# A change to a kernel

A Trainium2 kernel in Tile for eight cores. Each change is traced through the code before it is run; then its result is given, and at the end why.

## The inputs

From the reference program:

~~~python
kernel_name = 'mk_vit_tower_d1_tok_img2048_r4_a6f3b7'
~~~

The reference program's inputs, by name, type and shape, before any split over the cores:

~~~text
x: bfloat16 [16, 192, 64, 2]
L0_tok_log_dt: bfloat16 [192]
L0_tok_B_ri: bfloat16 [192, 64, 2]
L0_tok_inv_A_real: bfloat16 [192, 64]
L0_tok_A_imag: bfloat16 [192, 64]
L0_attn_weight_qkv: bfloat16 [3072, 512]
L0_attn_weight_proj: bfloat16 [512, 2048]
L0_ffn_router_weight: bfloat16 [64, 512]
L0_ffn_router_bias: bfloat16 [64]
L0_ffn_expert_bias: bfloat16 [64, 512]
~~~

## The kernel

This version passes the check below.

~~~python
import math
from contextlib import ExitStack
import ml_dtypes
import numpy as np
from concourse import mybir
from concourse.libnrt import PhysicalAddress
from concourse.replica_groups import get_dma_mask_from_physical, logical_to_physical_core_id
from concourse.kernels.custom_comms.mesh import tile_mesh_alltoall_device, tile_mesh_allgather_device
F32 = mybir.dt.float32
I32 = mybir.dt.int32
I16 = mybir.dt.int16
BF16 = mybir.dt.bfloat16
ACT = mybir.ActivationFunctionType
ALU = mybir.AluOpType
AX = mybir.AxisListType
NCORE = 8
B, H, N, L = 16, 192, 64, 512
HL = H // NCORE
CB = B // NCORE
TOK = CB * H
NA = L // 128
NH, NKV, D = 16, 4, 128
E_ = 64
GROUPS = [list(range(8))]
TWO_PI = 2.0 * math.pi
SIN_SCALE = TWO_PI * (1.0 - 1e-6) / 65536.0
NEG = -1.0e30
EPS = 1e-5
def input_shard_spec():
    ax = ("core_a", "core_b", "hbm")
    return {
        "x": (None, ax, None, None),
        "L0_tok_log_dt": (ax,),
        "L0_tok_B_ri": (ax, None, None),
        "L0_tok_inv_A_real": (ax, None),
        "L0_tok_A_imag": (ax, None),
        "L0_attn_weight_qkv": (ax, None),
        "L0_attn_weight_proj": (None, ax),
    }
NW = HL * 128
NG = 2 * HL * NA
B1, B0 = 8, 16
HM = 16
NM = HM * (B1 + B0)
ND = (HL - HM) * 128
KF, KR = 100, 56
MAGIC = 12582912.0
MAGIC_TURN = MAGIC * 65536.0
def _route(arm):
    rank = arm.logical % NCORE
    phys = [logical_to_physical_core_id(arm.logical - rank + r, arm.node_id_4) for r in range(NCORE)]
    masks = [get_dma_mask_from_physical(p, phys[0]) for p in phys]
    return rank, PhysicalAddress.from_phys(phys[0], node_id=arm.node_id_4), masks
def _tables():
    bf = ml_dtypes.bfloat16
    df = np.zeros((KF, NW + NG), np.float32)
    dr = np.zeros((KR, NM + NG + ND), np.float32)
    for h in range(HL):
        for piece in range(3):
            row = 32 * piece + h
            df[row, NG + h * 128 : NG + (h + 1) * 128] = np.arange(128) - 64
            for g in range(2):
                o = g * HL * NA + h * NA
                df[row, o : o + NA] = 128.0 * np.arange(NA) + 64
        for piece in range(2):
            row = 32 * piece + h
            if h < HM:
                dr[row, h * B1 : (h + 1) * B1] = B0 * np.arange(B1)
                o = HM * B1 + h * B0
                dr[row, o : o + B0] = np.arange(B0)
            else:
                o = NM + NG + (h - HM) * 128
                dr[row, o : o + 128] = np.arange(128)
            for g in range(2):
                o = g * HL * NA + h * NA
                dr[row, NM + o : NM + o + NA] = 128.0 * np.arange(NA)
    df[96, NG:] = 1.0
    df[97, : HL * NA] = 1.0
    df[98, HL * NA : NG] = 1.0
    df[99, NG:] = 1.0
    off = np.zeros((128, 128), np.float32)
    q = 16384.0
    off[96, 0::2] = q
    off[97, 0::2], off[97, 1::2] = q, -q
    off[98, :] = 2 * q
    off[99] = MAGIC
    swap = np.zeros((128, 128), np.float32)
    swap[np.arange(128), np.arange(128) ^ 1] = 1.0
    ident = np.eye(128, dtype=np.float32)
    i = np.arange(128)
    mask0 = np.where(i[None, :] <= i[:, None], 0.0, NEG)
    mask1 = np.where(np.arange(64)[None, :] <= (i % 64)[:, None], 0.0, NEG)
    consts = np.concatenate([ident, off, swap, mask0, mask1], axis=1)
    return df.astype(bf), dr.astype(bf), consts.astype(bf)
def kernel(tc, ins, outs):
    nc = tc.nc
    out = outs[0]
    df_np, dr_np, consts_np = _tables()
    df_d = nc.inline_tensor(df_np)
    dr_d = nc.inline_tensor(dr_np)
    consts_d = nc.inline_tensor(consts_np)
    x, log_dt, B_ri = ins["x"], ins["L0_tok_log_dt"], ins["L0_tok_B_ri"]
    invA, A_im = ins["L0_tok_inv_A_real"], ins["L0_tok_A_imag"]
    wqkv, wproj = ins["L0_attn_weight_qkv"], ins["L0_attn_weight_proj"]
    wr, rb, eb = ins["L0_ffn_router_weight"], ins["L0_ffn_router_bias"], ins["L0_ffn_expert_bias"]
    V, G, A, T = nc.vector, nc.gpsimd, nc.scalar, nc.tensor
    with ExitStack() as st:
        const = st.enter_context(tc.tile_pool(name="const", bufs=1))
        big = st.enter_context(tc.tile_pool(name="big", bufs=1))
        psum = st.enter_context(tc.psum_pool(name="psum", bufs=1))
        ssm_cm = tc.tile_pool(name="ssm", bufs=1)
        ssm = ssm_cm.__enter__()
        def ps(shape, dt, tag, name):
            return psum.tile(shape, dt, tag=tag, bufs={"q": 2, "s": 4, "t": 1, "o": 1}[tag], name=name)
        aim_b = ssm.tile([HL, N], BF16, name="aim_b")
        inv_b = ssm.tile([HL, N], BF16, name="inv_b")
        ldt_b = ssm.tile([HL, 1], BF16, name="ldt_b")
        bri = ssm.tile([HL, N, 2], BF16, name="bri")
        cst = const.tile([128, 576], BF16, name="cst")
        df = ssm.tile([KF, NW + NG], BF16, name="df")
        dr = ssm.tile([KR, NM + NG + ND], BF16, name="dr")
        xin = ssm.tile([128, 3, N * 2], BF16, name="xin")
        wq_nat = ssm.tile([128, 3, 512], BF16, name="wq_nat")
        wp_nat = const.tile([128, 4, 256], BF16, name="wp_nat")
        wr_nat = const.tile([E_, 512], BF16, name="wr_nat")
        rb_t = const.tile([1, E_], BF16, name="rb_t")
        eb_t = const.tile([E_, 512], BF16, name="eb_t")
        nc.sync.dma_start(out=inv_b[:], in_=invA[:, :])
        A.dma_start(out=ldt_b[:], in_=log_dt[:].unsqueeze(1))
        nc.sync.dma_start(out=aim_b[:], in_=A_im[:, :])
        A.dma_start(out=cst[:, 0:256], in_=consts_d[:, 0:256])
        nc.sync.dma_start(out=wr_nat[:], in_=wr[:, :])
        nc.sync.dma_start(out=wq_nat[:], in_=wqkv[:, :].rearrange("(j p) f -> p j f", p=128))
        nc.sync.dma_start(out=dr[:], in_=dr_d[:, :])
        A.dma_start(out=bri[:], in_=B_ri[:, :, :])
        nc.sync.dma_start(out=df[:, 0:1216], in_=df_d[:, 0:1216])
        nc.sync.dma_start(
            out=xin[:],
            in_=x[:, :, :, :].rearrange("c h n r -> (c h) (n r)").rearrange("(j p) f -> p j f", p=128),
        )
        nc.sync.dma_start(out=df[:, 1216:], in_=df_d[:, 1216:])
        nc.sync.dma_start(out=cst[:, 256:], in_=consts_d[:, 256:])
        nc.sync.dma_start(out=wp_nat[:], in_=wproj[:, :].rearrange("(m p) e -> p m e", p=128))
        nc.sync.dma_start(out=rb_t[:], in_=rb[:].unsqueeze(0))
        nc.sync.dma_start(out=eb_t[:], in_=eb[:, :])
        ident = cst[:, 0:128]
        swap = cst[:, 256:384]
        mask0 = cst[:, 384:512]
        mask1 = cst[:, 512:576]
        epst = const.tile([128, 1], F32, name="epst")
        G.memset(epst[:], EPS)
        lr = ssm.tile([KR, 128], BF16, name="lr")
        G.memset(lr[:], 0.0)
        onesd = const.tile([128, 128], BF16, name="onesd")
        G.memset(onesd[:], 1.0 / L)
        ones = const.tile([1, 128], BF16, name="ones")
        G.memset(ones[:], 1.0)
        order = tc.manual_schedule(
            engines={mybir.EngineType.PE, mybir.EngineType.DVE, mybir.EngineType.Activation, mybir.EngineType.Pool}
        )
        order.__enter__()
        warm = ssm.tile([1, 1], F32, name="warm")
        A.activation(warm[:], epst[0:1], ACT.Exp)
        P2 = [HL, N, 2]
        def flat(t):
            return t.rearrange("h n r -> h (n r)")
        def two(ap):
            return ap.unsqueeze(2).broadcast_to(P2)
        dt = ssm.tile([HL, 1], F32, name="dt")
        A.activation(dt[:], ldt_b[:], ACT.Exp)
        eA = ssm.tile(P2, F32, name="eA")
        A.activation(eA[:], two(inv_b[:]), ACT.Exp)
        wrm = const.tile([E_, 1], F32, name="wrm")
        wrc = const.tile([E_, 512], BF16, name="wrc")
        A.activation(wrc[:], wr_nat[:], ACT.Copy, scale=-1.0 / L, accum_out=wrm[:])
        A.activation(wrc[:], wr_nat[:], ACT.Identity, bias=wrm[:])
        wsq = ssm.tile([128, 3], F32, name="wsq")
        wq_c = ssm.tile([128, 3, 512], BF16, name="wq_c")
        A.activation(wq_c[:, 0], wq_nat[:, 0], ACT.Copy, scale=1.0 / L, accum_out=wsq[:, 0:1])
        par = ssm.tile([HL, 5, N, 2], BF16, name="par")
        V.tensor_copy(par[:, 0], ldt_b[:].unsqueeze(2).broadcast_to(P2))
        V.tensor_copy(par[:, 1], two(inv_b[:]))
        V.tensor_copy(par[:, 2, :, 0], aim_b[:])
        V.tensor_scalar(par[:, 2, :, 1], aim_b[:], -1.0, None, op0=ALU.mult)
        lf = ssm.tile([128, 128], BF16, name="lf")
        V.tensor_copy(lf[:], cst[:, 128:256])
        f, fr, re = (ssm.tile(P2, F32, name=n) for n in ("f", "fr", "re"))
        V.tensor_scalar(re[:], eA[:], dt[:], -1.0, op0=ALU.mult, op1=ALU.mult)
        V.tensor_scalar(f[:], two(aim_b[:]), dt[:], 65536.0 / TWO_PI, op0=ALU.mult, op1=ALU.mult)
        rrem = ssm.tile(P2, F32, name="rrem")
        G.tensor_copy(lr[0:HL], flat(re[:]))
        G.tensor_tensor(flat(rrem[:]), flat(re[:]), lr[0:HL], op=ALU.subtract)
        G.tensor_copy(lr[32 : 32 + HL], flat(rrem[:]))
        G.tensor_copy(par[:, 3], two(bri[:, :, 0]))
        G.tensor_copy(par[:, 4, :, 0], bri[:, :, 1])
        G.tensor_scalar(par[:, 4, :, 1], bri[:, :, 1], -1.0, 1.0, op0=ALU.mult, op1=ALU.mult)
        V.tensor_scalar(fr[:], f[:], MAGIC_TURN, MAGIC_TURN, op0=ALU.add, op1=ALU.subtract)
        V.tensor_tensor(fr[:], f[:], fr[:], op=ALU.subtract)
        rem = fr
        for piece in range(3):
            view = lf[32 * piece : 32 * piece + HL, :]
            V.tensor_copy(view, flat(rem[:]))
            if piece < 2:
                nxt = ssm.tile(P2, F32, name=f"rem{piece}")
                V.tensor_tensor(flat(nxt[:]), flat(rem[:]), view, op=ALU.subtract)
                rem = nxt
        wqT = big.tile([128, 3, NCORE, NA, 128], BF16, name="wqT")
        rx = big.tile([128, NCORE, CB, NA, HL], BF16, name="rx")
        rr = big.tile([128, CB, NCORE, HL], BF16, name="rr")
        wpT = big.tile([128, NCORE, 2, 576], BF16, name="wpT")
        xch = tc.collective(replica_groups=GROUPS, shared_outs=[wqT[:], rx[:], rr[:], wpT[:]], sems=6)
        cc = xch.__enter__()
        def send(i, dst, src, **pattern):
            return i, cc.remote_dma_broadcast_einops(dst, src, remote_sem=cc.sems[i], **pattern)
        def receive(i, inc, dst):
            cc.wait_inc(cc.sems[i], inc, acquire=[dst])
        wq_mine = ssm.tile([128, 3, NA, 128], BF16, name="wq_mine")
        tps, got_wq = {}, []
        def wq_turn(j):
            tps[j] = ps([128, NA, 128], BF16, "ott"[j], "tp")
            for a in range(NA):
                T.transpose(tps[j][:, a], wq_c[:, j, a * 128 : (a + 1) * 128], ident)
        def wq_send(j):
            got_wq.append(
                send(
                    3 + j, wqT[:, j].rearrange("p r a e -> p r (a e)"), wq_mine[:, j].rearrange("p a e -> p (a e)"),
                    repeat="R p f -> S p R f",
                )
            )
        def centre(j):
            V.tensor_scalar(wq_c[:, j], wq_nat[:, j], wsq[:, j : j + 1], None, op0=ALU.subtract)
        prT = ps([128, 5, HL], BF16, "s", "prT")
        for j in range(5):
            T.transpose(prT[:, j], flat(par[:, j]), ident[:HL, :HL])
        wrT = const.tile([128, NA, E_], BF16, name="wrT")
        tp = ps([128, NA, E_], BF16, "t", "tp3")
        for a in range(NA):
            T.transpose(tp[:, a, :], wrc[:, a * 128 : (a + 1) * 128], ident[:E_, :E_])
        def small(name, k=1, dtp=F32):
            return ssm.tile([128, k, HL] if k > 1 else [128, HL], dtp, name=name)
        centre(0)
        dtT, eAT, pT = small("dtT"), small("eAT"), small("pT", 3)
        A.activation(dtT[:], prT[:, 0], ACT.Exp)
        A.activation(eAT[:], prT[:, 1], ACT.Exp)
        A.copy(wrT[:], tp[:])
        V.tensor_copy(pT[:], prT[:, 2:5])
        aimT, bT = pT[:, 0], pT[:, 1:3]
        yi = small("yi", 2, I32)
        reT = small("reT")
        V.tensor_tensor(reT[:], eAT[:], dtT[:], op=ALU.mult)
        V.scalar_tensor_tensor(yi[:, 0], aimT, 65536.0 / TWO_PI, dtT[:], op0=ALU.mult, op1=ALU.mult)
        V.scalar_tensor_tensor(yi[:, 1], aimT, 32768.0 / TWO_PI, dtT[:], op0=ALU.mult, op1=ALU.mult)
        th = small("th")
        A.activation(th[:], reT[:], ACT.Tanh, scale=-0.5)
        den, a2 = small("den"), small("a2")
        G.tensor_tensor(den[:], eAT[:], eAT[:], op=ALU.mult)
        G.tensor_tensor(a2[:], aimT, aimT, op=ALU.mult)
        G.tensor_tensor(den[:], den[:], a2[:], op=ALU.add)
        mm = ssm.tile([128, NM], F32, name="mm")
        gmag = ssm.tile([128, NG], F32, name="gmag")
        mag = ssm.tile([128, HL, B1, B0], BF16, name="mag")
        magf = mag[:].rearrange("p h b c -> p (h b c)")
        for o, n, dst in (
            (0, NM, mm[:]),
            (NM, NG, gmag[:]),
            (NM + NG, 512, magf[:, HM * 128 : HM * 128 + 512]),
            (NM + NG + 512, 512, magf[:, HM * 128 + 512 :]),
        ):
            pr = ps([128, 512], F32, "q", "pr")
            T.matmul(pr[:, :n], lr[:], dr[:, o : o + n], start=True, stop=True)
            A.activation(dst, pr[:, :n], ACT.Exp)
            if o == NM:
                wq_turn(0)
        m1 = mm[:, 0 : HM * B1].rearrange("p (h b) -> p h b", h=HM)
        m0 = mm[:, HM * B1 :].rearrange("p (h b) -> p h b", h=HM)
        def mag_outer(i):
            hs = slice(4 * i, 4 * i + 4)
            G.tensor_tensor(
                mag[:, hs],
                m1[:, hs].unsqueeze(3).broadcast_to([128, 4, B1, B0]),
                m0[:, hs].unsqueeze(2).broadcast_to([128, 4, B1, B0]),
                op=ALU.mult,
            )
        V.tensor_reduce(wsq[:, 1:3], wq_nat[:, 1:3], axis=AX.X, op=ALU.add)
        V.tensor_scalar(wsq[:, 1:3], wsq[:, 1:3], 1.0 / L, None, op0=ALU.mult)
        V.tensor_copy(wq_mine[:, 0], tps[0][:])
        def b2(ap):
            return ap.unsqueeze(1).broadcast_to([128, 2, HL])
        p, s2, t0, e1 = small("p"), small("s2"), small("t0"), small("e1", 2)
        ma, mb, bb, ab, qq = (small(n, 2) for n in ("ma", "mb", "bb", "ab", "qq"))
        V.tensor_scalar(p[:], th[:], 1.0, None, op0=ALU.add)
        V.scalar_tensor_tensor(den[:], th[:], 1.0, den[:], op0=ALU.subtract, op1=ALU.mult)
        V.reciprocal(den[:], den[:])
        V.scalar_tensor_tensor(bb[:], bT, 2.0, b2(den[:]), op0=ALU.mult, op1=ALU.mult)
        V.tensor_tensor(ma[:], bb[:], b2(eAT[:]), op=ALU.mult)
        V.tensor_tensor(mb[:], bb[:], b2(aimT), op=ALU.mult)
        V.tensor_tensor(ab[:, 0], ma[:, 0], mb[:, 1], op=ALU.subtract)
        V.tensor_tensor(ab[:, 1], mb[:, 0], ma[:, 1], op=ALU.add)
        mag_outer(0)
        mag_outer(1)
        wq_send(0)
        mag_outer(2)
        def low16(ap):
            return ap.bitcast(I16)[..., ::2]
        sn = ssm.tile([128, NW], BF16, name="sn")
        wst = ssm.tile([128, NW], BF16, name="wst")
        def phase(o, n):
            pf = ps([128, 512], F32, "s", "pf")
            T.matmul(pf[:, :n], lf[0:KF, :], df[:, o : o + n], start=True, stop=True)
            return pf
        pfs = {}
        def sine(i):
            pf = pfs.pop(i)
            A.activation(sn[:, i * 512 : (i + 1) * 512], low16(pf[:]), ACT.Sin, scale=SIN_SCALE)
        def weight(eng, i):
            s = slice(i * 512, (i + 1) * 512)
            eng.tensor_tensor(wst[:, s], magf[:, s], sn[:, s], op=ALU.mult)
        centre(1)
        centre(2)
        pfg = phase(0, NG)
        ti = ssm.tile([128, NG], I32, name="ti")
        V.tensor_copy(ti[:], pfg[:, :NG])
        A.preload_act_table(ACT.Sin)
        syh = small("syh", 2)
        A.activation(
            syh[:].rearrange("p k h -> p (k h)"),
            low16(yi[:].rearrange("p k h -> p (k h)")),
            ACT.Sin,
            scale=SIN_SCALE,
        )
        gsin = ssm.tile([128, NG], F32, name="gsin")
        A.activation(gsin[:], low16(ti[:]), ACT.Sin, scale=SIN_SCALE)
        for i in (0, 1):
            pfs[i] = phase(NG + i * 512, 512)
        wq_turn(1)
        sine(0)
        cT = [ssm.tile([128, B, HL], BF16, name=f"cs{r}") for r in range(2)]
        ct = ps([128, 3, 128], BF16, "o", "ct")
        for j in range(3):
            T.transpose(ct[:, j, :], xin[:, j], ident)
        pfs[2] = phase(NG + 2 * 512, 512)
        A.copy(wq_mine[:, 1], tps[1][:])
        A.copy(cT[0][:].rearrange("p c h -> p (c h)"), ct[:].rearrange("p j q -> p (j q)"))
        ct1 = ps([128, B, HL], F32, "o", "ct1")
        T.matmul(ct1[:], swap, cT[0][:], start=True, stop=True)
        wq_turn(2)
        for i in (3, 4, 5):
            pfs[i] = phase(NG + i * 512, 512)
        mag_outer(3)
        weight(G, 0)
        wq_send(1)
        sine(1)
        A.copy(cT[1][:], ct1[:])
        weight(G, 1)
        sine(2)
        A.copy(wq_mine[:, 2], tps[2][:])
        for i in (3, 4, 5):
            sine(i)
        sy, sh = syh[:, 0], syh[:, 1]
        V.scalar_tensor_tensor(s2[:], sh, 2.0, sh, op0=ALU.mult, op1=ALU.mult)
        V.tensor_tensor(e1[:, 1], p[:], sy, op=ALU.mult)
        V.tensor_tensor(t0[:], s2[:], p[:], op=ALU.mult)
        gs = ssm.tile([128, 2, HL, NA], F32, name="gs")
        V.tensor_tensor(gs[:].rearrange("p g h a -> p (g h a)"), gmag[:], gsin[:], op=ALU.mult)
        V.scalar_tensor_tensor(e1[:, 0], th[:], 2.0, t0[:], op0=ALU.mult, op1=ALU.subtract)
        V.tensor_tensor(ma[:], e1[:], b2(ab[:, 0]), op=ALU.mult)
        V.tensor_tensor(mb[:], e1[:], b2(ab[:, 1]), op=ALU.mult)
        V.tensor_tensor(qq[:, 0], ma[:, 0], mb[:, 1], op=ALU.subtract)
        V.tensor_tensor(qq[:, 1], mb[:, 0], ma[:, 1], op=ALU.add)
        xr = ssm.tile([128, 2, HL, NA], F32, name="xr")
        xi = ssm.tile([128, 2, HL, NA], F32, name="xi")
        g12 = ssm.tile([128, 2, HL, NA], F32, name="g12")
        for dst, k in ((xr, 0), (xi, 1)):
            V.tensor_tensor(
                dst[:],
                gs[:],
                qq[:, k].unsqueeze(1).unsqueeze(3).broadcast_to([128, 2, HL, NA]),
                op=ALU.mult,
            )
        V.tensor_tensor(g12[:, 0], xr[:, 0], xi[:, 1], op=ALU.add)
        V.tensor_tensor(g12[:, 1], xr[:, 1], xi[:, 0], op=ALU.subtract)
        u = ssm.tile([128, 2, HL, NA, B], BF16, name="u")
        def outer(eng, hg, r):
            hs = slice(hg * 8, hg * 8 + 8)
            cv = cT[r][:, :, hs].rearrange("p c h -> p h c").unsqueeze(2).broadcast_to([128, 8, NA, B])
            gv = g12[:, r, hs].unsqueeze(3).broadcast_to([128, 8, NA, B])
            eng.tensor_tensor(u[:, r, hs], cv, gv, op=ALU.mult)
        snd_h = big.tile([128, B, NA, HL], BF16, name="snd_h")
        snd_r = big.tile([128, B, HL], BF16, name="snd_r")
        sq = ssm.tile([128, 3, B, NA, 8], BF16, name="sq")
        def ssm_heads(hg, parts=1):
            n = 8 // parts
            for part in range(parts):
                kp = ps([128, n, NA, B], F32, "s", "kp")
                h0 = hg * 8 + part * n
                for h in range(n):
                    for r in range(2):
                        T.matmul(
                            kp[:, h].rearrange("p a c -> p (a c)"),
                            wst[:, (h0 + h) * 128 : (h0 + h + 1) * 128],
                            u[:, r, h0 + h].rearrange("p a c -> p (a c)"),
                            start=r == 0,
                            stop=r == 1,
                        )
                hv = snd_h[:, :, :, h0 : h0 + n]
                (V.tensor_copy if part else A.copy)(hv.rearrange("p c a h -> p a c h"), kp[:].rearrange("p h a c -> p a c h"))
            return snd_h[:, :, :, hg * 8 : hg * 8 + 8]
        def norm_sums(hg, src, k, stt, o):
            for a in range(NA):
                T.matmul(
                    stt[:, k, :, o : o + 8], onesd[:], src[:, :, a],
                    start=a == 0, stop=a == NA - 1, skip_group_check=True,
                )
        def norm_scale():
            m2, var = (ssm.tile([128, B, HL], F32, name=k) for k in ("m2", "var"))
            for stt, hs in ((sttA, slice(0, 16)), (sttB, slice(16, 24))):
                A.activation(m2[:, :, hs], stt[:, 0], ACT.Square)
                V.tensor_tensor(var[:, :, hs], stt[:, 1], m2[:, :, hs], op=ALU.subtract)
            A.activation(var[:], var[:], ACT.Ln, bias=epst[:])
            A.activation(snd_r[:], var[:], ACT.Exp, scale=-0.5)
        outer(V, 0, 0)
        outer(V, 0, 1)
        outer(G, 1, 1)
        wq_send(2)
        outer(G, 2, 0)
        outer(V, 1, 0)
        weight(V, 2)
        weight(V, 3)
        h0 = ssm_heads(0)
        weight(V, 4)
        outer(V, 2, 1)
        weight(V, 5)
        h1 = ssm_heads(1)
        sttA = ps([128, 2, B, 16], F32, "q", "sttA")
        sttB = ps([128, 2, B, 8], F32, "o", "sttB")
        norm_sums(0, h0, 0, sttA, 0)
        h2 = ssm_heads(2, parts=2)
        A.preload_act_table_set("natural_log_exp_and_others")
        for hg, hv in enumerate((h0, h1, h2)):
            V.tensor_tensor(sq[:, hg], hv, hv, op=ALU.mult)
        norm_sums(0, sq[:, 0], 1, sttA, 0)
        norm_sums(1, h1, 0, sttA, 8)
        norm_sums(1, sq[:, 1], 1, sttA, 8)
        norm_sums(2, h2, 0, sttB, 0)
        norm_sums(2, sq[:, 2], 1, sttB, 0)
        got_x = send(
            1, rx[:].rearrange("p s c a h -> p s (c a h)"), snd_h[:].rearrange("p (s c) a h -> p s (c a h)", c=CB),
            rearrange="R P S F -> S P R F",
        )
        pb, p1s = [[], []], []
        for i in range(2):
            for c in range(CB):
                t = const.tile([128, 4, 64], BF16, name=f"pb{c}{i}")
                G.memset(t[:], 0.0)
                pb[c].append(t)
        for g in range(NKV):
            t = const.tile([128, 2, CB, 192], BF16, name=f"p1_{g}")
            G.memset(t[:, :, 1, 0:64], 0.0)
            p1s.append(t)
        for j in range(2):
            receive(*got_wq[j], wqT[:, j])
        receive(*got_x, rx[:])
        norm_scale()
        got_r = send(2, rr[:], snd_r[:], rearrange="R p (S c) h -> S p c R h")
        receive(*got_wq[2], wqT[:, 2])
        receive(*got_r, rr[:])
        wp_mine = big.tile([128, 2, 576], BF16, name="wp_mine")
        tp = ps([128, 2, 512], BF16, "t", "tp2")
        for k in range(2):
            for m in range(4):
                T.transpose(tp[:, k, m * 128 : (m + 1) * 128], wp_nat[:, m, k * 128 : (k + 1) * 128], ident)
        rp = ps([128, 2, E_], F32, "s", "rp")
        for k in range(2):
            for m in range(4):
                T.matmul(rp[:, k], wp_nat[:, m, k * 128 : (k + 1) * 128], wrT[:, m], start=m == 0, stop=m == 3)
        rbp = ps([128, E_], F32, "s", "rbp")
        T.matmul(rbp[:], ones[:], rb_t[:], start=True, stop=True)
        rbb = const.tile([128, E_], F32, name="rbb")
        ssm_cm.__exit__(None, None, None)
        sb = st.enter_context(tc.tile_pool(name="sb", bufs=2, reuse_waits="tile"))
        xT = big.tile([128, NA, TOK], BF16, name="xT")
        rk = rr[:].rearrange("p c r h -> p c (r h)")
        rlo, rhi = rk[:, :, 0:128], rk[:, :, 128:192]
        rq = const.tile([128, 3], F32, name="rq")
        rhc = const.tile([1, CB, 64], BF16, name="rhc")
        def by_token(dst, src):
            for o, n, c, r, h in ((0, 192, 0, 0, 0), (256, 120, 1, 0, 0), (376, 8, 1, 5, 0), (192, 16, 1, 5, 8), (208, 48, 1, 6, 0)):
                if n < HL:
                    G.tensor_copy(dst[:, :, o : o + n], src[:, r, c, :, h : h + n])
                else:
                    G.tensor_copy(
                        dst[:, :, o : o + n].rearrange("p a (r h) -> p a r h", h=HL),
                        src[:, r : r + n // HL, c].rearrange("p r a h -> p a r h"),
                    )
        scale = 1.0 / math.sqrt(D)
        oT = big.tile([128, NH, TOK], BF16, name="oT")
        vs = []
        def project_v():
            for t in range(3):
                vp = ps([128, NKV, D], F32, "q", "vp")
                for a in range(NA):
                    T.matmul(vp[:], xT[:, a, t * 128 : (t + 1) * 128], wqT[:, 2, 1::2, a], start=a == 0, stop=a == NA - 1)
                vt = const.tile([128, NKV, D], BF16, name=f"v{t}")
                A.mul(vt[:], vp[:], rq[:, t : t + 1])
                vs.append(vt)
        qkv = []
        for g in range(NKV):
            q0 = const.tile([128, 4, CB, 128], BF16, name=f"q0_{g}")
            q1 = const.tile([128, CB, 4, 64], BF16, name=f"q1_{g}")
            kt = const.tile([128, TOK], BF16, name=f"kt_{g}")
            qkv.append((q0, q1, kt))
        HEADS = (0, 1, 3, 2)
        def project(g, i):
            q0, q1, kt = qkv[g]
            blk = g * 6 + i
            slot = HEADS.index(i) if g == 0 and i < 4 else i
            pp = ps([128, TOK], F32, "q", "qkp")
            for a in range(NA):
                T.matmul(
                    pp[:].rearrange("p (c r h) -> p c r h", c=CB, r=NCORE),
                    wqT[:, blk % 3, blk // 3, a],
                    rx[:, :, :, a].rearrange("p r c h -> p c r h"),
                    start=a == 0,
                    stop=a == NA - 1,
                )
            v = pp[:].rearrange("p (c s) -> p c s", c=CB)
            lo, hi = v[:, :, 0:128], v[:, :, 128:192]
            if i == 4:
                V.scalar_tensor_tensor(
                    kt[:].rearrange("p (k s) -> p k s", k=3)[:, 0:3:2], lo, scale, rlo, op0=ALU.mult, op1=ALU.mult
                )
                V.scalar_tensor_tensor(
                    kt[:, 128:256].rearrange("p (c s) -> p c s", c=CB), hi, scale, rhi, op0=ALU.mult, op1=ALU.mult
                )
            elif g == 0 and slot < 3:
                eng = A.copy if slot else V.tensor_copy
                eng(q0[:, slot], lo)
                eng(q1[:, :, slot], hi)
            elif i % 2 or g == 0:
                V.tensor_tensor(q0[:, slot], lo, rlo, op=ALU.mult)
                V.tensor_tensor(q1[:, :, slot], hi, rhi, op=ALU.mult)
            else:
                A.copy(q0[:, slot], lo)
                A.copy(q1[:, :, slot], hi)
                G.tensor_tensor(q0[:, slot], q0[:, slot], rlo, op=ALU.mult)
                G.tensor_tensor(q1[:, :, slot], q1[:, :, slot], rhi, op=ALU.mult)
        class Soft:
            def __init__(self, g, c):
                self.g, self.c = g, c
                self.nm = sb.tile([128, 6], F32, tag="nm", bufs=4, name="nm")
                self.ss = sb.tile([128, 6], F32, tag="ss", bufs=4, name="ss")
                self.rs = sb.tile([128, 6], F32, tag="rs6", bufs=4, name="rs6")
                self.p0 = sb.tile([128, 4, 128], BF16, tag="p0", bufs=4, name="p0")
            def scores0(self):
                q0, _, kt = qkv[self.g]
                ko = self.c * 192 + (0 if self.c == 0 else 64)
                s0 = self.s0 = ps([128, 4, 128], F32, "s", "s0")
                T.matmul(s0[:], ident, mask0.unsqueeze(1).broadcast_to([128, 4, 128]), start=True, stop=False)
                for i in range(4):
                    T.matmul(s0[:, i], q0[:, i, self.c], kt[:, ko : ko + 128], start=False, stop=i == 3)
                V.tensor_reduce(self.nm[:, 0:4], s0[:], axis=AX.X, op=ALU.max, negate=True)
            def scores1(self):
                _, q1, kt = qkv[self.g]
                c = self.c
                mo = 128 if c == 0 else 0
                s1_ = self.s1 = ps([128, 2, 192], F32, "s", "s1_")
                T.matmul(
                    s1_[:, :, mo : mo + 64], ident, mask1.unsqueeze(1).broadcast_to([128, 2, 64]),
                    start=True, stop=False, skip_group_check=True,
                )
                for i in range(2):
                    T.matmul(
                        s1_[:, i], q1[:, c, 2 * i : 2 * i + 2].rearrange("p i s -> p (i s)"), kt[:, c * 192 : c * 192 + 192],
                        start=False, stop=i == 1, skip_group_check=True,
                    )
                V.tensor_reduce(self.nm[:, 4:6], s1_[:], axis=AX.X, op=ALU.max, negate=True)
            def exps0(self):
                for i in range(4):
                    A.activation(
                        self.p0[:, i], self.s0[:, i], ACT.Exp, bias=self.nm[:, i : i + 1], accum_out=self.ss[:, i : i + 1]
                    )
            def exps1(self):
                for i in range(2):
                    A.activation(
                        p1s[self.g][:, i, self.c], self.s1[:, i], ACT.Exp,
                        bias=self.nm[:, 4 + i : 5 + i], accum_out=self.ss[:, 4 + i : 5 + i],
                    )
            def scale0(self):
                p0, rs = self.p0, self.rs
                V.reciprocal(rs[:, 0:4], self.ss[:, 0:4])
                for i in range(4):
                    if i < 3:
                        V.tensor_scalar(p0[:, i], p0[:, i], rs[:, i : i + 1], None, op0=ALU.mult)
                    else:
                        G.tensor_scalar(p0[:, i], p0[:, i], rs[:, i : i + 1], 1.0, op0=ALU.mult, op1=ALU.mult)
            def scale1(self):
                p1, rs, c = p1s[self.g], self.rs, self.c
                V.reciprocal(rs[:, 4:6], self.ss[:, 4:6])
                V.tensor_scalar(p1[:, 0, c], p1[:, 0, c], rs[:, 4:5], None, op0=ALU.mult)
                G.tensor_scalar(p1[:, 1, c], p1[:, 1, c], rs[:, 5:6], 1.0, op0=ALU.mult, op1=ALU.mult)
        def transposed(sm, between=lambda: None):
            g, c = sm.g, sm.c
            p0, p1f = sm.p0, p1s[g][:].rearrange("p i c t -> p i (c t)")
            pt = ps([128, 1024], BF16, "t", "pt")
            for i in range(4):
                T.transpose(pt[:, i * 128 : (i + 1) * 128], p0[:, i], ident)
            ko = 0 if c == 0 else 256
            for i in range(2):
                T.transpose(pt[:, 512 + i * 128 : 640 + i * 128], p1f[:, i, ko : ko + 128], ident)
            for i in range(2):
                T.transpose(pt[:, 768 + i * 128 : 896 + i * 128], p1f[:, i, 128:256], ident)
            pts = sb.tile([128, 768], BF16, tag="pts", bufs=3, name="pts")
            V.tensor_copy(pts[:], pt[:, 0:768])
            between()
            rows = slice(64 * c, 64 * c + 64)
            A.copy(pb[c][g % 2][rows], pt[rows, 768:1024].rearrange("p (i s) -> p i s", i=4))
            return pts
        def values(g, c, pts):
            og = oT[:, 4 * g : 4 * g + 4]
            op = ps([128, 4, 128], F32, "o", "op")
            T.matmul(op[:].rearrange("p i s -> p (i s)"), vs[2 * c][:, g], pts[:, 0:512], start=True, stop=True)
            A.copy(og[:, :, 256 * c : 256 * c + 128], op[:])
            op1 = ps([128, 4, 64], F32, "t", "op1")
            T.matmul(op1[:], vs[1][:, g], pb[c][g % 2][:], start=True, stop=False)
            T.matmul(op1[:], vs[2 * c][:, g], pts[:, 512:768].rearrange("p (i s) -> p i s", i=4), start=False, stop=True)
            V.tensor_copy(og[:, :, 128 + 64 * c : 192 + 64 * c], op1[:])
        every_all = wqT[:].rearrange("p j r a e -> p (j r a e)").rearrange("p (t r l) -> p t r l", t=3, r=NCORE)
        to0 = tc.collective(replica_groups=GROUPS, shared_outs=[wqT[:]], sems=3)
        lgs, accs = {}, {}
        def proj(t, heads, first=False):
            ts = slice(t * 128, (t + 1) * 128)
            if first:
                lgs[t] = ps([128, E_], F32, "s" if t == 1 else "q", "lg")
                if t < 2:
                    accs[t] = [(ps([128, 512], F32, "s" if t else "q", "acc"), 0, 512)]
                else:
                    accs[t] = [(ps([128, 256], F32, "s", f"acc{o}"), o, 256) for o in (0, 256)]
                for a in range(NA):
                    T.matmul(lgs[t][:], xT[:, a, ts], wrT[:, a], start=a == 0, stop=False, skip_group_check=True)
                    for acc, o, n in accs[t]:
                        if o <= a * 128 < o + n:
                            T.matmul(acc[:, a * 128 - o : (a + 1) * 128 - o], xT[:, a, ts], ident, start=a * 128 == o, stop=False)
            def of(k):
                k = HEADS[k] if k < 4 else k
                return wpT[:, k // 2, k % 2]
            def logits(k):
                T.matmul(
                    lgs[t][:], oT[:, k, ts], of(k)[:, 512:576], start=False, stop=k == NH - 1, skip_group_check=True
                )
            def rows(k, part):
                acc, o, n = part
                T.matmul(acc[:], oT[:, k, ts], of(k)[:, o : o + n], start=False, stop=k == NH - 1)
            if len(accs[t]) == 1:
                for k in heads:
                    rows(k, accs[t][0])
                    logits(k)
            else:
                for part in accs[t]:
                    for k in heads:
                        rows(k, part)
                    if part is accs[t][0]:
                        for k in heads:
                            logits(k)
        def ffn(t):
            parts, lg = accs[t], lgs[t]
            w = lambda shape, name, dtp=F32: sb.tile(shape, dtp, tag=name, name=name)
            st6, mv, rs = w([128, 2, 6], "st6"), w([128, 2], "mv"), w([128, 1], "rs")
            for i, (acc, o, n) in enumerate(parts):
                V.bn_stats(st6[:, i], acc[:])
            V.bn_aggr(mv[:], st6[:, 0 : len(parts)])
            A.activation(rs[:], mv[:, 1:2], ACT.Ln, bias=epst[:])
            A.activation(rs[:], rs[:], ACT.Exp, scale=-0.5)
            yield
            lo, t8 = w([128, E_], "lo"), w([128, 8], "t8")
            V.scalar_tensor_tensor(lo[:], lg[:], rs[:], rbb[:], op0=ALU.mult, op1=ALU.add)
            V.max(t8[:], lo[:])
            nmx, e, z, e8, sk = w([128, 1], "nmx"), w([128, E_], "e"), w([128, 1], "z"), w([128, 8], "e8"), w([128, 1], "sk")
            V.tensor_scalar(nmx[:], t8[:, 0:1], -1.0, None, op0=ALU.mult)
            A.activation(e[:], lo[:], ACT.Exp, bias=nmx[:], accum_out=z[:])
            A.activation(e8[:], t8[:], ACT.Exp, bias=nmx[:], accum_out=sk[:])
            mr = w([128, E_], "mr")
            V.match_replace(mr[:], t8[:], lo[:], -3.0e38)
            yield
            rz, rsS, al, be = (w([128, 1], n) for n in ("rz", "rsS", "al", "be"))
            wf = w([128, E_], "wf", BF16)
            V.scalar_tensor_tensor(wf[:], mr[:], -2.9e38, e[:], op0=ALU.is_lt, op1=ALU.mult)
            V.reciprocal(rz[:], z[:])
            V.scalar_tensor_tensor(rsS[:], sk[:], rz[:], rs[:], op0=ALU.mult, op1=ALU.mult)
            yield
            wp_ = ps([E_, 128], BF16, "t", "wp_")
            T.transpose(wp_[:], wf[:], ident)
            wT = w([E_, 128], "wT", BF16)
            V.tensor_copy(wT[:], wp_[:])
            pe = ps([128, 512], F32, "o", "pe")
            T.matmul(pe[:], wT[:], eb_t[:], start=True, stop=True)
            V.tensor_scalar(al[:], rsS[:], 1.0, None, op0=ALU.add)
            V.scalar_tensor_tensor(be[:], rsS[:], -1.0, mv[:, 0:1], op0=ALU.mult, op1=ALU.mult)
            base = w([128, 512], "base")
            for acc, o, n in parts:
                A.activation(base[:, o : o + n], acc[:], ACT.Identity, scale=al[:], bias=be[:])
            yield
            mine = sb.tile([128, 512], BF16, tag="mine", bufs=3, name="mine")
            V.scalar_tensor_tensor(mine[:], pe[:], rz[:], base[:], op0=ALU.mult, op1=ALU.add)
            every = every_all[:, t]
            for arm in tc.SwitchCoreId([mybir.EngineType.Pool]):
                rank, pa, masks = _route(arm)
                if rank == 0:
                    if t == 0:
                        link.wait_entry_barrier(synchronizes=[wqT[:]])
                    link.wait_inc(link.sems[t], sum(m.bit_count() for m in masks[1:]), acquire=[every])
                else:
                    link.remote_dma(
                        every[:, rank], mine[:], remote_sem=link.sems[t],
                        pid=pa.pnc, routing_id=pa.rid, dma_engine_mask=masks[rank],
                    )
            ov = out[:, :, :].rearrange("(r c) h l -> c h r l", c=CB)
            for src, rs_ in ((mine[:].unsqueeze(1), slice(0, 1)), (every[:, 1:], slice(1, NCORE))):
                if t == 0:
                    nc.sync.dma_start(out=ov[0, 0:128, rs_], in_=src)
                elif t == 2:
                    nc.sync.dma_start(out=ov[1, 0:128, rs_], in_=src)
                else:
                    nc.sync.dma_start(out=ov[0, 128:192, rs_], in_=src[0:64])
                    nc.sync.dma_start(out=ov[1, 128:192, rs_], in_=src[64:128])
        def drain(gen):
            for _ in gen:
                pass
        for i in (0, 1, 3):
            project(0, i)
        V.tensor_copy(wp_mine[:, :, 0:512], tp[:])
        q0, q1, _ = qkv[0]
        V.tensor_tensor(q0[:, 0:3], q0[:, 0:3], rlo.unsqueeze(1).broadcast_to([128, 3, CB, 128]), op=ALU.mult)
        V.tensor_tensor(q1[:, :, 0:3], q1[:, :, 0:3], rhi.unsqueeze(2).broadcast_to([128, CB, 3, 64]), op=ALU.mult)
        project(0, 4)
        A.copy(wp_mine[:, :, 512:576], rp[:])
        A.copy(rbb[:], rbp[:])
        project(0, 2)
        by_token(xT, rx)
        got_wp = send(
            0, wpT[:].rearrange("p r k e -> p r (k e)"), wp_mine[:].rearrange("p k e -> p (k e)"), repeat="R p f -> S p R f"
        )
        receive(*got_wp, wpT[:])
        xch.__exit__(None, None, None)
        A.copy(rhc[:], rhi[0:1])
        rqp = ps([128, 3], F32, "o", "rqp")
        for i, m in enumerate((rlo[0:1, 0], rhc[:].rearrange("p c s -> p (c s)"), rlo[0:1, 1])):
            T.matmul(rqp[:, i : i + 1], m, ones[0:1, 0:1], start=True, stop=True)
        A.copy(rq[:], rqp[:])
        def heads(t, a, b):
            return lambda: proj(t, range(a, b), first=a == 0)
        fill = [(lambda g=g, i=i: project(g, i)) for g in range(1, NKV) for i in (4, 0, 1, 2, 3)]
        fill += [heads(t, a, a + 3) for t in range(2) for a in (0, 3, 6, 9)]
        counts = [(3, 1), (1, 1), (2, 1), (1, 1), (2, 1), (1, 1), (1, 1), (2, 1)]
        def take(n):
            for _ in range(n):
                fill.pop(0)()
        units = [(g, c) for g in range(NKV) for c in range(CB)]
        sms = [Soft(*units[n]) for n in range(2)]
        sms[0].scores0()
        sms[0].scores1()
        sms[0].exps0()
        sms[0].exps1()
        take(2)
        sms[1].scores0()
        sms[1].scores1()
        for n, (g, c) in enumerate(units):
            last = n == len(units) - 1
            sm = sms[n]
            sm.scale0()
            sm.scale1()
            if n == 0:
                take(counts[n][0])
                project_v()
            if not last:
                sms[n + 1].exps0()
            if n:
                take(counts[n][0])
            if last:
                proj(0, range(12, 16))
                f0, f1, f2 = ffn(0), ffn(1), ffn(2)
            pts = transposed(sm)
            if not last:
                sms[n + 1].exps1()
            if n + 2 < len(units):
                sms.append(Soft(*units[n + 2]))
                sms[-1].scores0()
                sms[-1].scores1()
            if last:
                link = to0.__enter__()
                next(f0)
            take(counts[n][1])
            values(g, c, pts)
        next(f0)
        proj(1, range(12, 16))
        proj(2, range(0, 4), first=True)
        next(f0)
        next(f0)
        proj(2, range(4, 8))
        next(f1)
        next(f1)
        drain(f0)
        proj(2, range(8, 12))
        next(f1)
        proj(2, range(12, 16))
        next(f1)
        next(f2)
        drain(f1)
        drain(f2)
        to0.__exit__(None, None, None)
        order.__exit__(None, None, None)
~~~

## The check

Each version is built for the chip and then run in the instruction-level simulator with its race detector on. The run must end, and the outputs must be finite and agree with the reference within bounds. A version can fail by a data race, a semaphore race, a deadlock, NaN or inf, wrong values, a read of memory that it has not written, or a refusal by the build. The simulator fills memory that was never written with NaN and refuses most reads of bytes that still belong to an earlier tile. Tile gives a tile its slot at its first write; tiles of one tag take their slots in the order in which the code first writes them, while other ready work may be reordered; a deadlock over slots is found when the kernel is built.

## Change 1, to the kernel above

~~~diff
--- before.py
+++ after.py
@@ -536,7 +536,7 @@
                 eng = A.copy if slot else V.tensor_copy
                 eng(q0[:, slot], lo)
                 eng(q1[:, :, slot], hi)
-            elif i % 2 or g == 0:
+            elif g == 0 or i in ((0, 2) if g == 1 else (1, 3)):
                 V.tensor_tensor(q0[:, slot], lo, rlo, op=ALU.mult)
                 V.tensor_tensor(q1[:, :, slot], hi, rhi, op=ALU.mult)
             else:
@@ -598,12 +598,13 @@
                 V.reciprocal(rs[:, 4:6], self.ss[:, 4:6])
                 V.tensor_scalar(p1[:, 0, c], p1[:, 0, c], rs[:, 4:5], None, op0=ALU.mult)
                 G.tensor_scalar(p1[:, 1, c], p1[:, 1, c], rs[:, 5:6], 1.0, op0=ALU.mult, op1=ALU.mult)
-        def transposed(sm, between=lambda: None):
+        def transposed(sm, mid):
             g, c = sm.g, sm.c
             p0, p1f = sm.p0, p1s[g][:].rearrange("p i c t -> p i (c t)")
             pt = ps([128, 1024], BF16, "t", "pt")
             for i in range(4):
                 T.transpose(pt[:, i * 128 : (i + 1) * 128], p0[:, i], ident)
+            mid()
             ko = 0 if c == 0 else 256
             for i in range(2):
                 T.transpose(pt[:, 512 + i * 128 : 640 + i * 128], p1f[:, i, ko : ko + 128], ident)
@@ -611,7 +612,6 @@
                 T.transpose(pt[:, 768 + i * 128 : 896 + i * 128], p1f[:, i, 128:256], ident)
             pts = sb.tile([128, 768], BF16, tag="pts", bufs=3, name="pts")
             V.tensor_copy(pts[:], pt[:, 0:768])
-            between()
             rows = slice(64 * c, 64 * c + 64)
             A.copy(pb[c][g % 2][rows], pt[rows, 768:1024].rearrange("p (i s) -> p i s", i=4))
             return pts
@@ -627,16 +627,18 @@
         every_all = wqT[:].rearrange("p j r a e -> p (j r a e)").rearrange("p (t r l) -> p t r l", t=3, r=NCORE)
         to0 = tc.collective(replica_groups=GROUPS, shared_outs=[wqT[:]], sems=3)
         lgs, accs = {}, {}
-        def proj(t, heads, first=False):
+        def proj(t, heads, first=False, rest=()):
             ts = slice(t * 128, (t + 1) * 128)
             if first:
-                lgs[t] = ps([128, E_], F32, "s" if t == 1 else "q", "lg")
+                if t < 2:
+                    lgs[t] = ps([128, E_], F32, "s" if t else "q", "lg")
                 if t < 2:
                     accs[t] = [(ps([128, 512], F32, "s" if t else "q", "acc"), 0, 512)]
                 else:
                     accs[t] = [(ps([128, 256], F32, "s", f"acc{o}"), o, 256) for o in (0, 256)]
+                for a in range(NA if t < 2 else 0):
+                    T.matmul(lgs[t][:], xT[:, a, ts], wrT[:, a], start=a == 0, stop=False, skip_group_check=True)
                 for a in range(NA):
-                    T.matmul(lgs[t][:], xT[:, a, ts], wrT[:, a], start=a == 0, stop=False, skip_group_check=True)
                     for acc, o, n in accs[t]:
                         if o <= a * 128 < o + n:
                             T.matmul(acc[:, a * 128 - o : (a + 1) * 128 - o], xT[:, a, ts], ident, start=a * 128 == o, stop=False)
@@ -658,9 +660,15 @@
                 for part in accs[t]:
                     for k in heads:
                         rows(k, part)
-                    if part is accs[t][0]:
+                    if part is accs[t][0] and not first and heads:
                         for k in heads:
                             logits(k)
+                if rest:
+                    lgs[t] = ps([128, E_], F32, "q", "lg")
+                    for a in range(NA):
+                        T.matmul(lgs[t][:], xT[:, a, ts], wrT[:, a], start=a == 0, stop=False, skip_group_check=True)
+                    for k in rest:
+                        logits(k)
         def ffn(t):
             parts, lg = accs[t], lgs[t]
             w = lambda shape, name, dtp=F32: sb.tile(shape, dtp, tag=name, name=name)
@@ -668,36 +676,38 @@
             for i, (acc, o, n) in enumerate(parts):
                 V.bn_stats(st6[:, i], acc[:])
             V.bn_aggr(mv[:], st6[:, 0 : len(parts)])
-            A.activation(rs[:], mv[:, 1:2], ACT.Ln, bias=epst[:])
-            A.activation(rs[:], rs[:], ACT.Exp, scale=-0.5)
+            G.tensor_scalar(rs[:], mv[:, 1:2], EPS, -0.5, op0=ALU.add, op1=ALU.pow)
             yield
             lo, t8 = w([128, E_], "lo"), w([128, 8], "t8")
             V.scalar_tensor_tensor(lo[:], lg[:], rs[:], rbb[:], op0=ALU.mult, op1=ALU.add)
             V.max(t8[:], lo[:])
-            nmx, e, z, e8, sk = w([128, 1], "nmx"), w([128, E_], "e"), w([128, 1], "z"), w([128, 8], "e8"), w([128, 1], "sk")
+            nmx, e, z, sk = w([128, 1], "nmx"), w([128, E_], "e"), w([128, 1], "z"), w([128, 1], "sk")
             V.tensor_scalar(nmx[:], t8[:, 0:1], -1.0, None, op0=ALU.mult)
             A.activation(e[:], lo[:], ACT.Exp, bias=nmx[:], accum_out=z[:])
-            A.activation(e8[:], t8[:], ACT.Exp, bias=nmx[:], accum_out=sk[:])
             mr = w([128, E_], "mr")
             V.match_replace(mr[:], t8[:], lo[:], -3.0e38)
             yield
             rz, rsS, al, be = (w([128, 1], n) for n in ("rz", "rsS", "al", "be"))
             wf = w([128, E_], "wf", BF16)
-            V.scalar_tensor_tensor(wf[:], mr[:], -2.9e38, e[:], op0=ALU.is_lt, op1=ALU.mult)
+            V.scalar_tensor_tensor(wf[:], mr[:], -2.9e38, e[:], op0=ALU.is_lt, op1=ALU.mult, accum_out=sk[:])
             V.reciprocal(rz[:], z[:])
             V.scalar_tensor_tensor(rsS[:], sk[:], rz[:], rs[:], op0=ALU.mult, op1=ALU.mult)
+            V.tensor_scalar(al[:], rsS[:], 1.0, None, op0=ALU.add)
+            V.scalar_tensor_tensor(be[:], rsS[:], -1.0, mv[:, 0:1], op0=ALU.mult, op1=ALU.mult)
             yield
             wp_ = ps([E_, 128], BF16, "t", "wp_")
             T.transpose(wp_[:], wf[:], ident)
             wT = w([E_, 128], "wT", BF16)
             V.tensor_copy(wT[:], wp_[:])
+            base = w([128, 512], "base")
+            for acc, o, n in parts:
+                if o:
+                    V.tensor_scalar(base[:, o : o + n], acc[:], al[:], be[:], op0=ALU.mult, op1=ALU.add)
+                else:
+                    A.activation(base[:, o : o + n], acc[:], ACT.Identity, scale=al[:], bias=be[:])
+            yield
             pe = ps([128, 512], F32, "o", "pe")
             T.matmul(pe[:], wT[:], eb_t[:], start=True, stop=True)
-            V.tensor_scalar(al[:], rsS[:], 1.0, None, op0=ALU.add)
-            V.scalar_tensor_tensor(be[:], rsS[:], -1.0, mv[:, 0:1], op0=ALU.mult, op1=ALU.mult)
-            base = w([128, 512], "base")
-            for acc, o, n in parts:
-                A.activation(base[:, o : o + n], acc[:], ACT.Identity, scale=al[:], bias=be[:])
             yield
             mine = sb.tile([128, 512], BF16, tag="mine", bufs=3, name="mine")
             V.scalar_tensor_tensor(mine[:], pe[:], rz[:], base[:], op0=ALU.mult, op1=ALU.add)
@@ -748,7 +758,7 @@
         A.copy(rq[:], rqp[:])
         def heads(t, a, b):
             return lambda: proj(t, range(a, b), first=a == 0)
-        fill = [(lambda g=g, i=i: project(g, i)) for g in range(1, NKV) for i in (4, 0, 1, 2, 3)]
+        fill = [(lambda g=g, i=i: project(g, i)) for g in range(1, NKV) for i in ((4, 0, 1, 2, 3) if g == 1 else (0, 4, 2, 1, 3))]
         fill += [heads(t, a, a + 3) for t in range(2) for a in (0, 3, 6, 9)]
         counts = [(3, 1), (1, 1), (2, 1), (1, 1), (2, 1), (1, 1), (1, 1), (2, 1)]
         def take(n):
@@ -778,31 +788,39 @@
             if last:
                 proj(0, range(12, 16))
                 f0, f1, f2 = ffn(0), ffn(1), ffn(2)
-            pts = transposed(sm)
+            def mid():
+                if n + 2 < len(units):
+                    sms.append(Soft(*units[n + 2]))
+                    sms[-1].scores0()
+                else:
+                    take(1)
+            pts = transposed(sm, mid)
             if not last:
                 sms[n + 1].exps1()
             if n + 2 < len(units):
-                sms.append(Soft(*units[n + 2]))
-                sms[-1].scores0()
                 sms[-1].scores1()
+                take(counts[n][1])
             if last:
                 link = to0.__enter__()
                 next(f0)
-            take(counts[n][1])
+                proj(2, range(0, 4), first=True)
             values(g, c, pts)
         next(f0)
         proj(1, range(12, 16))
-        proj(2, range(0, 4), first=True)
         next(f0)
+        proj(2, (), rest=range(0, 4))
         next(f0)
         proj(2, range(4, 8))
+        next(f0)
         next(f1)
         next(f1)
         drain(f0)
-        proj(2, range(8, 12))
+        next(f1)
+        proj(2, range(8, 10))
+        next(f1)
+        proj(2, range(10, 12))
         next(f1)
         proj(2, range(12, 16))
-        next(f1)
         next(f2)
         drain(f1)
         drain(f2)
~~~

### Trace

1. The hunks, in order.
 - `project`: the direct PSUM multiply on Vector becomes `g == 0 or i in ((0, 2) if g == 1 else (1, 3))`; touches q0, q1, tag q.
 - `transposed`: `mid()` runs after the four p0 transposes (tag t); `between` goes.
 - `proj`: for t=2, `lg` (tag q) is created later, under `rest`; the accs loop is split off.
 - `ffn`: `rs` from one GpSimd add and pow; `e8` goes; `sk` from `accum_out` of the `wf` op; `al`, `be`, `base` and `pe` move; one more yield.
 - `fill`: order (0, 4, 2, 1, 3) for g of 2 and 3.
 - Driver: `scores0` of unit n+2 in `mid`; for n=6 and 7 `take(1)` in `mid`; `proj(2, range(0, 4), first=True)` before the last `values`; a new sequence of `next` calls.

2. Project condition. For g=1, i=0 and 2 go to Vector, and 1 and 3 to ScalarE copies followed by `G.tensor_tensor` in place on SBUF. For g of 2 and 3 the split equals the old i % 2. Each Vector multiply has one PSUM input, `lo` or `hi`, with rlo or rhi in SBUF; the Trainium skill's page on PSUM allows one PSUM tensor input. GpSimd sees only SBUF. Every (g, i) still writes both its q0 and q1 slots.

3. Is a unit scored before its projections? `fill` holds 15 projects and 8 heads, 23. Taken: 2 up front, then by iteration 6, 8, 11, 13, 16, 18, 20, 23. At `mid` of n=0, 2+3=5 are done: all of g=1, as unit (1,0) needs. At `mid` of n=2, 8+2=10: all of g=2. At `mid` of n=4, 13+2=15: all of g=3. The new order permutes only inside a group, so kt is complete each time. For n<6 the second take remains, and for n=6 and 7 `mid` takes it, so 23 are consumed and `pop(0)` never runs dry.

4. Tag s, four slots. At `mid` of n=0 the earlier tiles are s0(0), s1(0), s0(1), s1(1). s0(2) takes s0(0)'s slot, whose last reader `exps0(0)` stands long before. `exps1(1)` follows `transposed`, then `scores1` takes s1(0)'s slot, also read already. At n=6, `mid` takes index 19, `proj(1, 0..3, first)`: lg1 and acc1 take the slots of s0(6) and s1(6), read at n=5. At n=7, `proj(2, first)` needs two s tiles; s0(7) and s1(7) were read by `exps0` and `exps1` during n=6. lg1 and acc1 hold the other two. No wait points forward.

5. Does `mid` block the transposes circularly? PE order is four transposes into pt, s0 matmuls, four more transposes. Vector order is the max reduction, then the `pts` copy. The s0 matmuls need q0 and kt, from Vector, ScalarE and GpSimd instructions issued earlier; none of those needs pt. Inside `mid` no tile of tag t is written, so pt keeps its single slot. The p1 transposes still precede `exps1(n+1)`, so for c=0 the zeroed columns 192:256 of p1f are still read before unit (g,1) overwrites them.

6. Heads against oT. Index 15 at n=4 reads heads 0–2 of block 0, written by `values(0,0)`. Index 17 at n=5 reads heads 6–8; head 8 comes from `values(2,0)` at n=4. Index 22 in `mid` of n=7 reads heads 9–11 of block 1, from n=4 and n=5. The moved `proj(2, 0..4)` reads heads 0–3 of tokens 256:384, written by `values(0,1)` at n=1. Heads 12–15 of blocks 1 and 2 come after the loop, after `values(3,1)`. All are written first.

7. lg2. In the first call, `not first` is false, so no logits run on a missing tile. `proj(2, (), rest=range(0, 4))` has empty heads, creates lg in q, runs four xT matmuls with start at a=0, then logits 0–3. Later calls give logits 4–7, 8–9, 10–11 and 12–15, with stop at k=15: sixteen heads, once each. Rows run 0–3, 4–7, 8–9, 10–11, 12–15 for both parts. acc256 starts at a=2; the start clears the bank's bits and a=3 overwrites on clear bits.

8. Does lg2's slot free? Tag q holds lg0 and acc0. lg0's last reader is `lo` in f0's second stage, run by the `next(f0)` right after the loop, before the `rest` call. acc0 remains until f0's fourth stage. PE waits only on that earlier Vector read.

9. Generator stages are now six: statistics, lo, wf, base, pe, mine. f0: stage 1 at n=7, then 2, 3, 4, 5 and the drain for 6. f1: 1 and 2 before that drain, 3 after it, then 4, 5, drain. f2: stage 1 before `drain(f1)`, the rest at the end. `lgs[2]` is looked up at f2's first `next`, by when it exists. pe (one o slot): f0's is read by `mine` in `drain(f0)`, ahead of f1's fifth stage; f1's is drained before f2's. wp_ (one t slot): copied to wT in the same stage, and op1 of n=7 is evacuated before f0's fourth. Double-buffered tags: f2 begins after f0 has ended.

10. GpSimd `rs`: mv and rs are SBUF float32, so the engine can reach them. The value is (var + EPS)^-0.5, the old exp(-0.5·ln(var + EPS)). The Trainium skill does not say whether GpSimd offers pow; no printed line rules it out.
   Queue question: can rank 0's Pool, waiting in `link.wait_inc`, starve f2's `rs`? That `rs` follows `drain(f0)`, so rank 0 waits for the seven other cores' block-0 sends. Those need their own f0, not f2 nor any later result of rank 0. The wait ends. f1's `rs` precedes the switch.

11. `sk`: `accum_out` sums is_lt × e, which is e on the eight replaced entries, equal to the old sum of exp(t8 − max). It is float32 although wf is bf16, so the sum is not kept in low precision. sk is written before `rsS` reads it. Whether this builder method takes `accum_out` is not printed; the Vector page describes ops with accumulator outputs generally.

12. `base`: al and be are now written in stage 3, read in stage 4. For acc256, `V.tensor_scalar` has one PSUM input and two float32 [128,1] scalars, giving al·acc + be as the activation does. Both halves of `base` are filled before `mine`. For t<2, o is 0 and ScalarE covers all 512 columns.

13. Forecast. Slots, reads and counts all close. The riskiest new access is lg2 taking lg0's q bank, closed by the `lo` instruction in f0's second stage standing ahead of the `rest` call. What remains is whether the builder accepts pow on GpSimd and `accum_out` on `scalar_tensor_tensor`; nothing printed refuses either. The version is expected to pass.

Verdict before the run: it passes the check (chance of passing: 77 in 100).

### Result

The version was refused by the build.

~~~text
AssertionError: tensor_scalar on nc.gpsimd: op0=add and op1=pow must each be one of bypass, add, subtract, mult, max, min, is_equal, is_gt, is_ge, is_le, is_lt, the Pool engine's TENSOR_SCALAR op set (neuron-cc: NCC_IXCG966 "Instruction engine check failed (Pool)"; a bit-vector op pair is a Vector-engine-only form there, NCC_IBIR766). not_equal and the bit-vector ops run on nc.vector.tensor_scalar; divide, pow, mod and abs_max on neither engine's tensor_scalar
~~~

## Trying a fix

The message refuses a GpSimd `tensor_scalar` with op0=add and op1=pow. Only one printed line has that pair: `G.tensor_scalar(rs[:], mv[:, 1:2], EPS, -0.5, op0=ALU.add, op1=ALU.pow)`, put into the first stage of `ffn` by change 1. `add` is in the listed Pool set, `pow` is not, and the message denies `pow` to Vector's `tensor_scalar` too, so moving the line to `V` would fail as well. Every other printed GpSimd `tensor_scalar` uses mult twice. Steps 10 and 13 left this acceptance open.

A repair has to supply (var + EPS)^-0.5 in `rs` before the first yield, from supported operations. ScalarE's Ln with bias `epst` followed by Exp with scale -0.5 does so and keeps to the loaded exp-and-ln table set; a square root would need another set. Only the faulty line changes.

~~~diff
--- before.py
+++ after.py
@@ -677,5 +677,6 @@
                 V.bn_stats(st6[:, i], acc[:])
             V.bn_aggr(mv[:], st6[:, 0 : len(parts)])
-            G.tensor_scalar(rs[:], mv[:, 1:2], EPS, -0.5, op0=ALU.add, op1=ALU.pow)
+            A.activation(rs[:], mv[:, 1:2], ACT.Ln, bias=epst[:])
+            A.activation(rs[:], rs[:], ACT.Exp, scale=-0.5)
             yield
             lo, t8 = w([128, E_], "lo"), w([128, 8], "t8")
~~~

The refused operation is gone, and both activations stood in the passing kernel with the same operands. They read `mv` and write `rs` before the stage that consumes `rs`; ScalarE waits there only on earlier Vector statistics, so no cycle or extra slot appears. The remaining risk is a fault hidden behind the refusal: the build stopped before `accum_out` on `scalar_tensor_tensor`, the split `base` and the later lg2. Their traced order closes, so a pass is more likely than not. Chance of passing: 84 in 100.

The patched version passed the check.

The run confirms that replacing the one refused instruction is enough for the check: the build accepts it, `accum_out` on `scalar_tensor_tensor` is taken too, and the outputs agree; it was not run on a chip. The patch cures the fault and adds no ordering beyond the data. It gives up one part of the change, moving the work for `rs` from ScalarE to GpSimd. The remaining hunks passed only together, and none was tested alone.

## Why change 1 failed

The rule comes from the message: both ops of a `tensor_scalar` on `nc.gpsimd` must belong to that instruction's op set on the Pool engine. The message names only the engine, the instruction and the two ops, and no shape, address or value. That `mv` and `rs` are float32 SBUF tiles, which GpSimd may access, therefore gives no permission. Before the change `rs` was made by two ScalarE activations, so the rule never met these lines.

On a chip. The build refuses this version, so no program exists and nothing reaches a chip.

The trace in hindsight. Step 10 went wrong. It reached the right line, wrote "no printed line rules it out" and went on to the queue question. Missing evidence was taken as permission, and step 13 repeated it with "nothing printed refuses either" and forecast a pass. The printed code gave a warning: `ALU.pow` appears nowhere in the passing kernel, which makes the reciprocal root with `ACT.Ln` and `ACT.Exp`. That does not prove a refusal, but the choice of op should have stayed open as the leading risk, where step 13 ranked lg2's bank first.

Step 10's premise that rank 0's Pool is "waiting in `link.wait_inc`" is also false: by default that call executes nothing and holds no engine, and this core's later uses of `every` wait. Its conclusion, that f2's `rs` is not starved, still stands. The doubt in steps 11 and 13 about `accum_out` on `scalar_tensor_tensor` did not come true: the patched version keeps that line and passed.

To carry over. When a change puts an ALU op on an engine's `tensor_scalar` for the first time, check both op0 and op1 against that engine's op set for that instruction; legal operands and memory do not settle it, and an op that nothing printed supports there should stay open as the leading risk.
